# A change to a kernel

A Trainium2 kernel in Tile. Each change is traced through the code before it is run; then its result is given, and at the end why.

## The inputs

From the reference program:

~~~python
kernel_name = 'mk_cond_seq_d2_seqx_r4_2b03b8'
~~~

The reference program's inputs, by name, type and shape:

~~~text
x: float32 [32, 64, 512]
pos_BxS: int32 [32, 64]
cond_2048: float32 [32, 512]
L0_cond_ln1_w: float32 [512]
L0_cond_ln1_tw: float32 [512, 512]
L0_cond_ln2_w: float32 [512]
L0_cond_ln2_tw: float32 [512, 512]
L0_cond_Wq: float32 [512, 512]
L0_cond_Wk: float32 [64, 512]
L0_cond_Wv: float32 [64, 512]
L0_cond_Wo: float32 [512, 512]
L0_cond_Wg: float32 [2048, 512]
L0_cond_Wu: float32 [2048, 512]
L0_cond_Wd: float32 [512, 2048]
L1_cond_W_ada: float32 [1024, 512]
L1_cond_b_ada: float32 [1024]
L1_cond_Wq: float32 [512, 512]
L1_cond_Wkd: float32 [128, 512]
L1_cond_Wku: float32 [128, 128]
L1_cond_Wvu: float32 [128, 128]
L1_cond_Wo: float32 [512, 512]
~~~

## The kernel

This version passes the check below. Parts that the changes do not touch are left out, as marked.

~~~python
from contextlib import ExitStack
import numpy as np
import concourse.bass as bass
import concourse.tile as tile
from concourse import mybir
from concourse._compat import with_exitstack
from concourse.masks import make_identity
F32 = mybir.dt.float32
I32 = mybir.dt.int32
AF = mybir.ActivationFunctionType
ALU = mybir.AluOpType
AX = mybir.AxisListType
PSUM = bass.MemoryType.PSUM
P = 128
B, S, D = 32, 64, 512
T = B * S
KC = D // P
UT = 256
US = UT // S
NU = T // UT
HT = UT // 2
FF = 2048
NP = FF // P // 2
HD0, HALF0 = 64, 32
HD1, HALF1 = 32, 16
NKV1 = 4
LAT = 128
# ... lines 28 to 36 left out
TURN = (0.15911865234375, 3.628432750701904e-05, 6.4192136051133275e-09, 1.4247115856860781e-12)
ROUND = 12582912.0
WARM = 11
TWO_PI = float(np.nextafter(np.float32(2 * np.pi), np.float32(0)))
C_COND, C_VECS, C_CS1, C_MASK, C_FREQ = 0, KC * B, KC * B + 16, KC * B + 16 + 2 * S, KC * B + 20 + 2 * S
C_ALL = C_FREQ + 1
class Job:
    def __init__(self, pieces, total=1.0, rank=0):
        self.pieces, self.total, self.rank = pieces, total, rank
        self.done, self.ready = 0.0, 0.0
class Order:
    def __init__(self):
        self.now = 0.0
    def run(self, jobs, until=(), width=99):
        waiting = [j for j in jobs if j.rank > 0]
        live = [j for j in jobs if j.rank <= 0]
        while True:
            while waiting and sum(j.rank > 0 for j in live) < width:
                live.append(waiting.pop(0))
            if not live or (until and not any(j in live + waiting for j in until)):
                return live + waiting
            able = [j for j in live if j.ready <= self.now] or [min(live, key=lambda j: j.ready)]
            job = min(able, key=lambda j: (max(j.rank, 0), j.done / j.total))
            self.now = max(self.now, job.ready)
            got = next(job.pieces, None)
            if got is None:
                live.remove(job)
                continue
            cost, latency = got
            self.now += cost
            job.done += cost
            job.ready = self.now + latency
@with_exitstack
def two_blocks(ctx: ExitStack, tc: tile.TileContext, a: dict, out: bass.AP):
    nc = tc.nc
    const = ctx.enter_context(tc.tile_pool(name="const", bufs=1))
    wk = ctx.enter_context(tc.tile_pool(name="wk", bufs=2))
    dram = ctx.enter_context(tc.tile_pool(name="dram", bufs=1, space=bass.MemoryType.DRAM))
    psum = ctx.enter_context(tc.tile_pool(name="psum", bufs=2, space=PSUM))
    BANKS = {"at": 2, "gu": 2, "acc": 4}
    def bank(tag, name):
        return psum.tile([P, 512], F32, tag=tag, name=name, bufs=BANKS[tag])
    homes = {"now": ("at",), "n": 0}
    def abank(name):
        tags = homes["now"]
        homes["n"] += 1
        return bank(tags[homes["n"] % len(tags)], name)
    def fixed(tag, shape, dtype=F32):
        return const.tile(shape, dtype, tag=tag, name=tag)
    def work(tag, shape, name, bufs=2):
        return wk.tile(shape, F32, tag=tag, name=name, bufs=bufs)
    ident = fixed("ident", [P, P])
# ... lines 89 to 92 left out
    for _ in range(WARM):
        nc.tensor.matmul(idle[:, :P], ones, ones, start=True, stop=True)
    spread = fixed("spread", [P, US, P])
    nc.gpsimd.memset(spread, 0.0)
    for q in range(US):
        rows = slice(q * HALF0, (q + 1) * HALF0)
        block = ident[rows, rows].unsqueeze(1).to_broadcast([HALF0, 4, HALF0])
        nc.gpsimd.tensor_copy(spread[rows, q].rearrange("p (q f) -> p q f", f=HALF0), block)
    sign_of = fixed("sign_of", [P, 1])
    nc.vector.memset(sign_of[:64], 1.0)
    nc.vector.memset(sign_of[64:], -1.0)
    eps0 = fixed("eps0", [P, 1])
    nc.gpsimd.memset(eps0, EPS0)
    eps1 = fixed("eps1", [P, 1])
    nc.gpsimd.memset(eps1, EPS1)
    quarter = fixed("quarter", [P, 1])
    nc.gpsimd.memset(quarter, float(np.float32(np.pi / 2)))
    small = fixed("small", [P, C_ALL])
    nc.sync.dma_start(small, a["small"])
    condT = small[:, C_COND:C_VECS].rearrange("p (k b) -> p k b", b=B)
    vecs = small[:, C_VECS:C_CS1]
    cs1 = small[:, C_CS1:C_MASK].rearrange("p (w s) -> p w s", s=S)
    kmask = small[:, C_MASK:C_FREQ]
    freq = small[:, C_FREQ:C_ALL]
    kblk0 = [fixed(f"kblk0{i}", [P, US, 2, S]) for i in range(2)]
    vblk0 = [fixed(f"vblk0{i}", [P, US, 2, S]) for i in range(2)]
    vblk1 = [fixed(f"vblk1{i}", [P, US, 2, 2 * HD1]) for i in range(2)]
    s0a = fixed("s0a", [P, KC, B])
    s0b = fixed("s0b", [P, KC, B])
    s1 = fixed("s1", [P, KC, B])
    t1 = fixed("t1", [P, KC, B])
    angle = fixed("angle", [P, 2, NU * S])
    wqkv = fixed("wqkv", [P, KC, 640])
    wo0 = fixed("wo0", [P, KC, D])
    wq1 = fixed("wq1", [P, KC, D])
# ... lines 128 to 131 left out
    XB = 5
    def load_x(u):
        xt = work("x", [P, KC, UT], f"x_{u}", XB)
        nc.sync.dma_start(xt, a["x"][u])
        x_units[u] = xt
    MW = 4
    OF = {"P1": (4, "B11"), "P6": (1, "T2"), "P5": (0, "T1"), "P7": (2, "T3")}
    OF |= {"P2": (5, "B21"), "P3": (3, "B22"), "P4": (6, "T4")}
    kept = [dram.tile([P, 4, 2 * P], F32, tag=f"sums{i}", name=f"sums{i}") for i in range(3 * NP)]
# ... lines 141 to 146 left out
    def load_sets(upto):
        for n in range(len(sets), min(upto, len(sequence))):
            m, q = sequence[n]
            i = 3 * (q % NP) + m
            t = work("mw", [P, 7, 2 * P], f"set_{n}", MW)
            nc.sync.dma_start(t[:, 4:7], a["wmlp"][i][:, 0:3])
            if q < NP:
                odd[n] = work("a21", [P, 2 * P], f"a21_{n}", 2)
                nc.sync.dma_start(odd[n], a["wmlp"][i][:, 3])
            else:
                nc.sync.dma_start(t[:, 0:4], kept[i])
            sets[n] = t
    def combine(n):
        if n < len(sequence) and sequence[n][1] < NP:
            t, a21 = sets[n], odd[n]
            e = nc.gpsimd if n < 2 else nc.vector
            e.tensor_tensor(t[:, 0], a21, t[:, 6], ALU.add)
            e.tensor_tensor(t[:, 1], t[:, 0], t[:, 4], ALU.subtract)
            e.tensor_tensor(t[:, 2], t[:, 4], a21, ALU.subtract)
            nc.gpsimd.tensor_tensor(t[:, 3], t[:, 5], t[:, 1], ALU.subtract)
    def done_with(m, q):
        n = place[m, q]
        if q < NP:
            nc.sync.dma_start(kept[3 * (q % NP) + m], sets[n][:, 0:4])
        load_sets(n + 1 + MW)
    mods = []
    def load_mod(i):
        mods.append([])
        for j, tag in enumerate((("mw", "mw"), ("mw", "mw"), ("h2", "h2"), ("sq", "kb1"))[i]):
            bufs = {"mw": MW, "h2": 2}.get(tag, 1)
            t = work(tag, [P, KC, D // 2], f"mod_{i}_{j}", bufs)
            nc.sync.dma_start(t, a["mod"][i][:, :, j * 256 : (j + 1) * 256])
            mods[i] += [t[:, :, c * P : (c + 1) * P] for c in range(2)]
    load_mod(0)
    load_x(0)
    positions = []
    def load_positions(u0):
        t = work("pos", [P, 2 * S], f"pos_{u0}", 1).bitcast(I32)
        nc.sync.dma_start(t, a["pos"][:, u0 * S : (u0 + 2) * S])
        positions.append(t)
# ... lines 187 to 191 left out
    def modulation(i):
        dst = (s0a, s0b, s1, t1)[i]
        ps = abank(f"ps_mod{i}")
        for k in range(KC):
            for c in range(KC):
                nc.tensor.matmul(
                    ps[c * B : (c + 1) * B, :P],
                    condT[:, k, :],
                    mods[i][c][:, k, :],
                    start=(k == 0),
                    stop=(k == KC - 1),
                )
        rows = work("latT1", [P, UT], f"rows_{i}", 1)[:, :P]
        nc.vector.tensor_copy(rows, ps[:, :P])
        yield 1.2, 0.5
# ... lines 207 to 217 left out
    def angles(u0):
        cols = slice(u0 * S, (u0 + 2) * S)
        def some(tag, name, cols=512, bufs=2):
            return work(tag, [P, cols], f"{name}_{u0}", bufs)[:, : 2 * S]
        posi = positions.pop()
        posf, sign = some("u", "posf"), some("v", "sign")
        ang, lo, hi, prod = some("p0", "ang"), some("p0", "lo"), some("pT0", "hi", 512, 1), some("r0", "prod", UT, 1)
        acc, rnd = angle[:, 0, cols], angle[:, 1, cols]
        nc.vector.tensor_copy(posf, posi)
        nc.vector.tensor_scalar(sign, posf, 0.0, None, ALU.is_ge)
        nc.vector.tensor_scalar(sign, sign, 2.0, -1.0, ALU.mult, ALU.add)
        nc.vector.tensor_tensor(posf, posf, sign, ALU.mult)
        nc.vector.tensor_scalar(ang, posf, freq, None, ALU.mult)
        nc.vector.scalar_tensor_tensor(lo, ang, 4097.0, ang, ALU.mult, ALU.subtract)
        nc.vector.scalar_tensor_tensor(hi, ang, 4097.0, lo, ALU.mult, ALU.subtract)
        nc.vector.tensor_tensor(lo, ang, hi, ALU.subtract)
        def fraction(dst, src):
            nc.vector.tensor_scalar(rnd, src, ROUND, ROUND, ALU.add, ALU.subtract)
            nc.vector.tensor_tensor(dst, src, rnd, ALU.subtract)
        first = True
        for piece, turn in ((hi, 0), (hi, 1), (lo, 0), (hi, 2), (lo, 1)):
            nc.vector.tensor_scalar(prod, piece, TURN[turn], None, ALU.mult)
            if first:
                fraction(acc, prod)
                first = False
            else:
                fraction(prod, prod)
                nc.vector.tensor_tensor(acc, acc, prod, ALU.add)
        nc.vector.scalar_tensor_tensor(acc, lo, TURN[2], acc, ALU.mult, ALU.add)
        nc.vector.scalar_tensor_tensor(acc, ang, TURN[3], acc, ALU.mult, ALU.add)
        fraction(prod, acc)
        nc.vector.tensor_scalar(lo, prod, 0.25, None, ALU.add)
        fraction(hi, lo)
        nc.scalar.activation(acc, hi, AF.Sin, scale=TWO_PI)
        nc.scalar.activation(rnd, prod, AF.Sin, scale=TWO_PI)
        nc.vector.tensor_tensor(rnd, rnd, sign, ALU.mult)
        if u0 + 2 < NU:
            load_positions(u0 + 2)
    def first_angles(u):
        cols = slice(u * S, (u + 1) * S)
        big = work("hc", [P, 768], f"turns_{u}")
        prods = big[:, : 5 * S].rearrange("p (k c) -> p k c", c=S)
        rnds = big[:, 5 * S : 10 * S].rearrange("p (k c) -> p k c", c=S)
        posf, f = big[:, 10 * S : 11 * S], big[:, 11 * S :]
        few = work("u", [P, 512], f"few_{u}").rearrange("p (k c) -> p k c", c=S)
        ang, lo, hi, acc, size, sign, sine = (few[:, k] for k in range(7))
        nc.vector.tensor_copy(posf, positions[0][:, cols])
        nc.scalar.activation(ang, posf, AF.Abs, scale=freq)
        nc.vector.scalar_tensor_tensor(lo, ang, 4097.0, ang, ALU.mult, ALU.subtract)
        nc.vector.scalar_tensor_tensor(hi, ang, 4097.0, lo, ALU.mult, ALU.subtract)
        nc.vector.tensor_tensor(lo, ang, hi, ALU.subtract)
        nc.scalar.activation(sign, posf, AF.Sign)
        for k, (piece, turn) in enumerate(((hi, 0), (hi, 1), (hi, 2), (lo, 0), (lo, 1))):
            nc.scalar.mul(prods[:, k], piece, TURN[turn])
        nc.vector.tensor_scalar(rnds, prods, ROUND, ROUND, ALU.add, ALU.subtract)
        nc.vector.tensor_tensor(prods, prods, rnds, ALU.subtract)
        nc.vector.tensor_reduce(acc, prods.rearrange("p k c -> p c k"), AX.X, ALU.add)
        nc.vector.scalar_tensor_tensor(acc, lo, TURN[2], acc, ALU.mult, ALU.add)
        nc.vector.scalar_tensor_tensor(acc, ang, TURN[3], acc, ALU.mult, ALU.add)
        nc.vector.tensor_scalar(rnds[:, 0], acc, ROUND, ROUND, ALU.add, ALU.subtract)
        nc.vector.tensor_tensor(f, acc, rnds[:, 0], ALU.subtract)
        nc.scalar.activation(size, f, AF.Abs)
        nc.scalar.activation(angle[:, 0, cols], size, AF.Sin, scale=-TWO_PI, bias=quarter)
        nc.scalar.activation(sine, f, AF.Sin, scale=TWO_PI)
        nc.vector.tensor_tensor(angle[:, 1, cols], sine, sign, ALU.mult)
    def spread_out(ps, of):
        for b in range(US):
            nc.tensor.matmul(ps[..., b, :], spread[:, b], of, start=True, stop=True)
    def tables(u, r):
        ps = abank(f"tab_{u}").rearrange("p (i b s) -> p i b s", i=2, s=S)
        spread_out(ps, angle[:, :, u * S : (u + 1) * S])
        cs = work("cs", [P, 2, UT], f"cs_{u}", 1)
        cos, sin = cs[:, 0], cs[:, 1]
        ps = ps.rearrange("p i b s -> p i (b s)")
        nc.vector.tensor_tensor(cos, ps[:, 0], r, ALU.mult)
        nc.vector.scalar_tensor_tensor(sin, ps[:, 1], sign_of, r, ALU.mult, ALU.mult)
        return cos, sin
# ... lines 295 to 301 left out
        ps = abank(f"tab_{u}").rearrange("p (i b s) -> p i b s", i=2, s=S)
# ... lines 303 to 306 left out
        ps = ps.rearrange("p i b s -> p i (b s)")
# ... lines 308 to 312 left out
    def per_seq(s, u):
        return s[:, :, US * u : US * (u + 1)].unsqueeze(3).to_broadcast([P, KC, US, S])
    def by_seq(ap):
        return ap.rearrange("p c (b s) -> p c b s", s=S)
    def all_chunks(row):
        return row.unsqueeze(1).to_broadcast([P, KC, UT])
    RING = {"h": 2, "p": 2, "pT1": 2}
    def space(room, tag, columns, name):
        if tag in room:
            return room[tag].pop(0)[:, :columns]
        return work(tag + room["ring"], [P, columns], f"{name}", RING.get(tag, RING.get(tag + room["ring"], 1)))
    def tile4(room, tag, name):
        return space(room, tag, KC * UT, name).rearrange("p (c t) -> p c t", t=UT)
    def total_of(room, t, name):
        total = space(room, "tot", UT, f"tot_{name}")
        nc.gpsimd.tensor_tensor(t[:, 0:2], t[:, 0:2], t[:, 2:4], ALU.add)
        nc.gpsimd.tensor_tensor(total, t[:, 0], t[:, 1], ALU.add)
        return total
    def mean_of(parts, name):
        ps = abank(name)
        for k, part in enumerate(parts):
            nc.tensor.matmul(ps[:, :UT], ones, part, start=(k == 0), stop=(k == len(parts) - 1))
        return ps[:, :UT]
    def inverse_root(mean, eps, r):
        nc.scalar.activation(r, mean, AF.Sqrt, bias=eps)
        nc.vector.reciprocal(r, r)
    def root_by_quarters(parts, eps, r, name):
        ps = abank(name)
        for k, part in enumerate(parts):
            for b in range(US):
                nc.tensor.matmul(
                    ps[b * HALF0 : (b + 1) * HALF0, :S],
                    ones[:, :HALF0],
                    part[:, b * S : (b + 1) * S],
                    start=(k == 0),
                    stop=(k == len(parts) - 1),
                )
        inverse_root(ps[:, :S], eps, r)
    def root_row(parts, eps, room, name):
        r = space(room, "r", UT, f"r_{name}")[:, :S]
        root_by_quarters(parts, eps, r, f"qs_{name}")
        pr = abank(f"row_{name}")[:, :UT]
        spread_out(pr.rearrange("p (b s) -> p b s", s=S), r)
        return pr
    def rms(u, s, h, room, name):
        x = x_units[u]
        lean = "lean" in room
        sq = tile4(room, "h", f"sq_{name}") if lean else work("sq", [P, KC, UT], f"sq_{name}", 1)
# ... lines 361 to 379 left out
    def by_row(h, r):
        nc.vector.tensor_tensor(h, h, all_chunks(r), ALU.mult)
    def project(ps, w, cols, h):
        for k in range(KC):
            nc.tensor.matmul(ps, w[:, k, cols], h[:, k, :], start=(k == 0), stop=(k == KC - 1))
    def rotate(dst, src, cos, sin, shape, name):
        rows = dst.shape[0]
        half = rows // 2
        lo, hi = slice(0, half), slice(half, rows)
        u, v = (work(tag, [P, 512], f"{tag}_{name}") for tag in "uv")
        def cut(t, r):
            t = t[r, : shape[1] * shape[2]]
            return t.rearrange("p (c t) -> p c t", t=shape[2])
        every = slice(0, rows)
        nc.vector.tensor_tensor(cut(u, every), src[every], cos, ALU.mult)
        nc.vector.tensor_tensor(cut(v, lo), src[hi], sin[hi], ALU.mult)
        nc.vector.tensor_tensor(cut(v, hi), src[lo], sin[lo], ALU.mult)
        nc.gpsimd.tensor_tensor(dst, cut(u, every), cut(v, every), ALU.add)
    def softmax(sc, scale, name, p):
        heads = [P, 8, S]
        s3 = sc.rearrange("p (h k) -> p h k", k=S)
        mx = work("mx", [P, 8], f"mx_{name}", 2)
        nc.vector.tensor_reduce(mx, s3, AX.X, ALU.max)
        p3 = p.rearrange("p (h k) -> p h k", k=S)
        nc.vector.tensor_tensor(p3, s3, mx.unsqueeze(2).to_broadcast(heads), ALU.subtract)
        nc.scalar.activation(p, p, AF.Exp, scale=scale)
        sm = work("sm", [P, 8], f"sm_{name}", 2)
        nc.vector.tensor_reduce(sm, p3, AX.X, ALU.add)
        nc.vector.reciprocal(sm, sm)
        nc.gpsimd.tensor_tensor(p3, p3, sm.unsqueeze(2).to_broadcast(heads), ALU.mult)
        return p
    def turned(p, name, pT):
        pp = abank(f"pp_{name}").rearrange("p (c t) -> p c t", c=KC)
        for c in range(KC):
            nc.tensor.transpose(pp[:, c, :], p[:, c * P : (c + 1) * P], ident)
        nc.scalar.copy(pT, pp.rearrange("p c t -> p (c t)"))
        return pT
    def output(u, cT, w, name, last=False):
        x = x_units[u]
        for h in range(2):
            po = abank(f"po_{name}_{h}").rearrange("p (c t) -> p c t", c=2)
            for c in range(2):
                o = 2 * h + c
                project(po[:, c], w, slice(o * P, (o + 1) * P), cT)
            part = slice(2 * h, 2 * h + 2)
            nc.vector.tensor_tensor(x[:, part], x[:, part], po, ALU.add)
            yield 3.4, 2.0 * h
            if last:
                nc.sync.dma_start(out[u][:, part], x[:, part])
    mlp_in = {}
    def attention0(u, room, early=None, late=None):
        kb, vb = kblk0[u % 2], vblk0[u % 2]
        lean = "lean" in room
# ... lines 433 to 443 left out
        qT = tile4(room, "qT", f"qT0_{u}")
        def query(i):
            q = abank(f"q0_{u}_{i}").rearrange("p (c t) -> p c t", c=2)
            for c in range(2):
                project(q[:, c], wqkv, slice((2 * i + c) * P, (2 * i + c + 1) * P), h)
            two = [P, 2, UT]
            rotate(
                qT[:, 2 * i : 2 * i + 2],
                q,
                cos.unsqueeze(1).to_broadcast(two),
                sin.unsqueeze(1).to_broadcast(two),
                two,
                f"q0_{u}_{i}",
            )
        query(0)
        yield 3.4, 0.0
        kv = abank(f"kv0_{u}")
        project(kv[:, :UT], wqkv, slice(D, D + P), h)
        ku = work("u", [P, 512], f"ku_{u}")[:HD0, :UT]
        kw = work("v", [P, 512], f"kw_{u}")[:HD0, :UT]
        a_, b_ = slice(0, HALF0), slice(HALF0, HD0)
        nc.vector.tensor_tensor(ku, kv[:HD0, :UT], cos[:HD0], ALU.mult)
        nc.vector.tensor_tensor(kw[a_], kv[b_, :UT], sin[HD0 : HD0 + HALF0], ALU.mult)
        nc.vector.tensor_tensor(kw[b_], kv[a_, :UT], sin[a_], ALU.mult)
        vT = work("vT", [P, US, 2, S], f"vT_{u}", 1)
        twice = [HD0, US, 2, S]
        nc.vector.tensor_tensor(
            vT[HD0:],
            kv[HD0:, :UT].rearrange("p (b s) -> p b s", s=S).unsqueeze(2).to_broadcast(twice),
            r[HD0:].rearrange("p (b s) -> p b s", s=S).unsqueeze(2).to_broadcast(twice),
            ALU.mult,
        )
        if lean:
            nc.vector.tensor_tensor(ku, ku, kw, ALU.add)
        for i, part in enumerate((a_, b_)):
            for hh in range(2):
                to = slice((2 * i + hh) * HALF0, (2 * i + hh + 1) * HALF0)
                if lean:
                    nc.scalar.copy(kb[to, :, hh, :], ku[part].rearrange("p (b s) -> p b s", s=S))
                    continue
                ins = [t[part].rearrange("p (b s) -> p b s", s=S) for t in (ku, kw)]
                nc.vector.tensor_tensor(kb[to, :, hh, :], *ins, ALU.add)
        yield 1.7, 0.0
        query(1)
        yield 3.4, 0.0
# ... lines 489 to 491 left out
        for i in range(2):
            rows = slice(i * S, (i + 1) * S)
            nc.scalar.copy(vb[rows, :, i, :], vt[rows, :, :HD0])
        yield 0.3, 4.5
        ps = []
        for t in range(2):
            sc = abank(f"sc0_{u}_{t}")
            for c in range(KC):
                for b in range(2):
                    rows = slice(b * S, (b + 1) * S)
                    cols = slice((2 * t + b) * S, (2 * t + b + 1) * S)
                    nc.tensor.matmul(
                        sc[rows, c * P : (c + 1) * P],
                        qT[:, c, cols],
                        kb[:, 2 * t + b].rearrange("p h k -> p (h k)"),
                        start=True,
                        stop=True,
                    )
            ps.append(softmax(sc, HD0**-0.5, f"0_{u}_{t}", space(room, "p", 512, f"p0_{u}_{t}")))
            yield 1.0, (5.0 if "lean" in room else 7.0) * t
        cT = tile4(room, "h", f"cT0_{u}")
        for t in range(2):
            pT = turned(ps[t], f"0_{u}_{t}", space(room, "pT", 512, f"pT0_{u}_{t}")).rearrange("p (c t) -> p c t", c=KC)
            yield 0.5, 1.2
            cx = abank(f"cx0_{u}_{t}").rearrange("p (b c s) -> p b c s", b=2, c=KC)
            for b in range(2):
                nc.tensor.matmul(
# ... lines 519 to 544 left out
    def attention1(u, room):
        vb = room.get("vb", vblk1[u % 2])
        x = x_units[u]
        lean = "lean" in room
# ... lines 549 to 558 left out
        sq = tile4(room, "h", f"sq1_{u}") if lean else work("sq", [P, KC, UT], f"sq1_{u}", 1)
        for part in (slice(0, 2), slice(2, 4)) if lean else (slice(0, 4),):
# ... lines 561 to 572 left out
        for part in (slice(0, 2), slice(2, 4)) if lean else (slice(0, 4),):
# ... lines 574 to 583 left out
        qT = tile4(room, "qT", f"qT1_{u}")
        cos, sin = cs1[:, 0, :], cs1[:, 1, :]
        def query(i):
            q = abank(f"q1_{u}_{i}")
            for c in range(2):
                project(q[:, c * UT : (c + 1) * UT], wq1, slice((2 * i + c) * P, (2 * i + c + 1) * P), h)
            many = [P, 2 * US, S]
            rotate(
                qT[:, 2 * i : 2 * i + 2].rearrange("p c (b s) -> p (c b) s", s=S),
                q.rearrange("p (c s) -> p c s", s=S),
                cos.unsqueeze(1).to_broadcast(many),
                sin.unsqueeze(1).to_broadcast(many),
                many,
                f"q1_{u}_{i}",
            )
        query(0)
        yield 3.4, 0.0
        kv = abank(f"kv1_{u}")
# ... lines 602 to 613 left out
            few,
            f"k1_{u}",
        )
        kb = space(room, "kb", KC * UT, f"kb1_{u}").rearrange("p (b g s) -> p b g s", b=US, g=NKV1)
        wide = [P, US, NKV1, S]
        mask = kmask.unsqueeze(1).unsqueeze(3).to_broadcast(wide)
        nc.gpsimd.tensor_tensor(kb, kr.unsqueeze(2).to_broadcast(wide), mask, ALU.mult)
        for t in range(2):
            for b in range(2):
# ... lines 623 to 629 left out
        query(1)
        yield 3.4, 4.5
        cT = tile4(room, "h", f"cT1_{u}")
        def scores(t, h_):
            sc = abank(f"sc1_{u}_{t}_{h_}")
            for j in range(2):
                for b in range(2):
                    cols = slice((2 * t + b) * S, (2 * t + b + 1) * S)
                    nc.tensor.matmul(
                        sc[b * S : (b + 1) * S, j * 256 : (j + 1) * 256],
                        qT[:, 2 * h_ + j, cols],
                        kb[:, 2 * t + b].rearrange("p g k -> p (g k)"),
                        start=True,
                        stop=True,
                    )
            name = f"1_{u}_{t}_{h_}"
            return softmax(sc, HD1**-0.5, name, space(room, "p", 512, f"p{name}"))
        def context(t, ps):
            pTs = []
            for h_ in range(2):
                name = f"1_{u}_{t}_{h_}"
                pT = turned(ps[h_], name, space(room, "pT", 512, f"pT{name}"))
                pTs.append(pT.rearrange("p (j m t) -> p j m t", j=2, m=2))
                yield 0.5, 1.2 * h_
            cx = abank(f"cx1_{u}_{t}").rearrange("p (b c s) -> p b c s", b=2, c=KC)
            for h_ in range(2):
                for b in range(2):
                    for m in range(2):
                        nc.tensor.matmul(
                            cx[m * S : (m + 1) * S, b, 2 * h_ : 2 * h_ + 2, :],
                            vb[:, 2 * t + b, m, :],
                            pTs[h_][:, :, m, b * S : (b + 1) * S],
                            start=True,
                            stop=True,
                        )
            to = cT[:, :, t * P : (t + 1) * P].rearrange("p c (b s) -> p b c s", s=S)
            for b in range(2):
                nc.scalar.copy(to[:, b], cx[:, b])
            yield 1.0, 1.5 * t
        ps = []
        for t in range(2):
            for h_ in range(2):
                ps.append(scores(t, h_))
                yield 1.0, 0.0 if lean and not t else (5.0 if lean else 7.0) * h_
            if not lean:
                yield from context(t, ps[-2:])
        if lean:
            yield from context(0, ps[:2])
            yield from context(1, ps[2:])
        yield from output(u, cT, wo1, f"1_{u}", True)
    finished = set()
    acts = {}
    def product(ps, p, w, b, start=False, stop=False):
        slot, of = OF[p]
        for k in range(2):
            nc.tensor.matmul(
                ps, w[:, slot, k * P : (k + 1) * P], b[of][:, k], start=start and k == 0, stop=k == 1, skip_group_check=True
            )
# ... lines 688 to 690 left out
        ps = bank("gu", f"gu_{m}_{q}").rearrange("p (r t) -> p r t", t=HT)
# ... lines 692 to 702 left out
    def last_products(m, q, ps, u2, c):
        w, b = sets[place[m, q]], mlp_in[q // NP]
        for i, p in ((0, "P2"), (2, "P3"), (3, "P4")):
            product(ps[:, i], p, w, b, stop=p == "P4")
        nc.vector.tensor_tensor(
            c.rearrange("p (a b) t -> p a b t", b=2)[:, :, 1],
            ps[:, 2:4],
            u2.unsqueeze(1).to_broadcast([P, 2, HT]),
            ALU.add,
        )
        done_with(m, q)
    def gated(q, ps, c, gate):
        act = work("act", [P, 4, HT], f"act_{q}")
        nc.vector.tensor_tensor(act[:, 0], gate[:, 0], ps[:, 0], ALU.mult)
        nc.gpsimd.tensor_tensor(act[:, 1:4], gate[:, 1:4], c[:, 1:4], ALU.mult)
        td = work("td", [P, 4, HT], f"td_{q}")
        nc.gpsimd.tensor_tensor(td[:, 0:2], act[:, 1:3], act[:, 0:2], ALU.subtract)
        nc.gpsimd.tensor_tensor(td[:, 2], act[:, 2], td[:, 0], ALU.subtract)
        nc.gpsimd.tensor_tensor(td[:, 3], act[:, 3], td[:, 2], ALU.subtract)
        of = {"B11": act[:, 0], "B22": act[:, 2], "B21": act[:, 3]}
        acts[q] = of | {"T1": td[:, 0], "T3": td[:, 1], "T2": td[:, 2], "T4": td[:, 3]}
    SEVEN = ("P1", "P6", "P5", "P7", "P2", "P3", "P4")
    sums_of = {}
    def down(q):
        u = q // NP
        if q % NP == 0:
            banks = [bank("acc", f"down_{u}_{i}").rearrange("p (r c t) -> p r c t", r=2, t=HT) for i in range(4)]
            sums_of[u] = {p: banks[i // 2][:, i % 2] for i, p in enumerate(SEVEN)}
        w, b = sets[place[2, q]], acts[q]
        for i, p in enumerate(SEVEN):
            slot, of = OF[p]
            for c in range(2):
                nc.tensor.matmul(
                    sums_of[u][p][:, c],
                    w[:, slot, c * P : (c + 1) * P],
                    b[of],
                    start=q % NP == 0 and i % 2 == 0 and c == 0,
                    stop=q % NP == NP - 1 and (i % 2 == 1 or p == "P4") and c == 1,
                )
            if i == 3:
                yield 1.8, 0.0
        combine(place[2, q] + 2)
        done_with(2, q)
        if q % NP == NP - 1:
            x, s_ = x_units[u], sums_of[u]
            low, high = slice(0, HT), slice(HT, UT)
            x11, x12, x21, x22 = (x[:, r_, c_] for r_ in (slice(0, 2), slice(2, 4)) for c_ in (low, high))
            e, u2, w2 = (work("ev", [P, 2, HT], f"ev{i}_{u}", 3) for i in range(3))
            nc.scalar.copy(e, s_["P1"])
            nc.vector.tensor_tensor(u2, e, s_["P6"], ALU.add)
            nc.vector.tensor_tensor(w2, u2, s_["P5"], ALU.add)
            for to, own, more in (
                (x11, "P2", e), (x12, "P3", w2), (x22, "P7", w2), (x21, "P7", u2), (x21, "P4", None)
            ):
                nc.vector.tensor_tensor(to, to, s_[own], ALU.add)
                if more is not None:
                    nc.gpsimd.tensor_tensor(to, to, more, ALU.add)
            finished.add(u)
# ... lines 761 to 778 left out
    A0, A1, M = 27.0, 24.0, 74.0
    order = Order()
    def other_mods():
        for i in range(1, 4):
            yield from modulation(i)
            if i == 1:
                load_sets(MW)
    def early():
        first_angles(0)
        first_angles(1)
        positions.pop()
        load_positions(2)
        for z in (kblk0[0], vblk0[0], kblk0[1], vblk0[1], *vblk1):
            nc.gpsimd.memset(z, 0.0)
    def second(u, room=None):
        room = room or {"ring": "1"}
        while u not in finished:
            yield 0.0, 1.0
        yield from attention1(u, room)
        if u + XB < NU:
            load_x(u + XB)
    everywhere = ("at", "gu", "acc", "acc")
    homes["now"] = everywhere
    for _ in modulation(0):
# ... lines 803 to 805 left out
    load_mod(3)
    head = [
        Job(attention0(0, {"ring": "0", "lean": True}, early), A0, 1),
        Job(attention0(1, {"ring": "1", "lean": True}, late=lambda: angles(2)), A0, 2),
    ]
    others = Job(other_mods(), 5.4, 3)
    rest = order.run([*head, others], until=(head[0],))
    if others in rest:
# ... lines 814 to 823 left out
    def behind():
        for u in range(6):
            yield from second(u)
# ... lines 827 to 830 left out
        must = [now]
# ... lines 832 to 841 left out
    homes["now"] = everywhere
    def spare(tag, cols, name, bufs=2):
        return work(tag, [P, cols], f"own_{name}", bufs)
    nc.gpsimd.memset(vblk0[0], 0.0)
    two = [spare("h2", 1024, f"h2{i}") for i in range(2)]
    few = spare("cs", 512, "few", 1)
    sixth = {
        "ring": "0",
        "lean": True,
        "vb": vblk1[0],
        "p": [t[:, j * 512 : (j + 1) * 512] for t in two for j in range(2)],
        "latT": [few[:, :UT]],
        "kr": [few[:, UT:]],
        "kb": [spare("x", 1024, "kb6", XB)],
    }
    big = [spare("mw", 1792, f"mw{j}", MW) for j in range(4)]
    seventh = {
        "ring": "-",
# ... lines 860 to 864 left out
        "r": [big[0][:, 1536:]],
        "p": [spare(tag, 512, f"{tag}{i}") for tag in ("gate", "act") for i in range(2)],
        "pT": [big[1][:, 1024:1536], big[2][:, 1024:1536]] * 2,
        "qT": [big[2][:, :1024]],
        "kb": [big[3][:, :1024]],
    }
    last = down(NU * NP - 1)
    tail = [Job(second(6 + i, room), A1, 2 + i) for i, room in enumerate((sixth, seventh))]
    order.run([*rest, Job(last, 3.0, 1), *tail])
def _lay(w):
    return np.ascontiguousarray(w.T.reshape(-1, P, w.shape[0]).transpose(1, 0, 2))
def _quarters(w, down):
    if down:
        q = w.reshape(2, 2 * P, 2, NP, P).transpose(3, 4, 0, 2, 1)
    else:
        q = w.reshape(2, NP, P, 2, 2, P).transpose(1, 5, 0, 3, 4, 2)
    return q.reshape(NP, P, 4, 2 * P)[:, :, [0, 1, 3, 2]]
def _column(v):
    return v.reshape(-1, P).T
def kernel(**inputs):
    import concourse.bacc as bacc
    from concourse.bass_utils import run_bass_kernel_spmd as run
    i = {k: np.asarray(v) for k, v in inputs.items()}
    wq0 = i["L0_cond_Wq"].reshape(4, 2, 2, HALF0, D).transpose(0, 2, 1, 3, 4).reshape(D, D)
    wq1 = i["L1_cond_Wq"].reshape(NKV1, 4, 2, HALF1, D).transpose(1, 2, 0, 3, 4).reshape(D, D)
    wku = i["L1_cond_Wku"].reshape(NKV1, 2, HALF1, LAT).transpose(1, 0, 2, 3).reshape(P, LAT)
    wo1 = i["L1_cond_Wo"].reshape(D, NKV1, 4, HD1).transpose(0, 2, 1, 3).reshape(D, D)
    f1 = 1.0 / 10000.0 ** (np.arange(0, HD1, 2) / HD1)
    e1 = f1[np.arange(P) % HALF1][:, None] * np.arange(S)[None, :]
    sign = np.where(np.arange(P) < 64, 1.0, -1.0)[:, None]
    cs1 = np.concatenate([np.cos(e1), sign * np.sin(e1)], 1).astype(np.float32)
    mask = (np.arange(P)[:, None] % 64 // HALF1 == np.arange(NKV1)).astype(np.float32)
    freq = np.tile(np.array(INV_FREQ0, np.float32), 4)[:, None]
    lay_mod = np.concatenate([_lay(i[k]) for k in ("L0_cond_ln1_tw", "L0_cond_ln2_tw", "L1_cond_W_ada")], 2)
    by_unit = i["x"].reshape(NU, UT, KC, P).transpose(0, 3, 2, 1)
    arrays = {
        "x": np.ascontiguousarray(by_unit),
        "pos": np.repeat(i["pos_BxS"].reshape(NU, US, S).transpose(1, 0, 2).reshape(US, 1, NU * S), HALF0, 1).reshape(P, NU * S),
        "small": np.concatenate(
            [
# ... lines 905 to 908 left out
                cs1,
                mask,
                freq,
            ],
            1,
        ),
        "mod": np.ascontiguousarray(lay_mod.reshape(P, KC, 4, D).transpose(2, 0, 1, 3)),
        "wqkv": _lay(np.concatenate([wq0, i["L0_cond_Wk"], i["L0_cond_Wv"]], 0)),
        "wo0": _lay(i["L0_cond_Wo"]),
        "wmlp": np.stack(
            [_quarters(i[k], k == "L0_cond_Wd") for k in ("L0_cond_Wg", "L0_cond_Wu", "L0_cond_Wd")], 1
        ).reshape(3 * NP, P, 4, 2 * P),
# ... lines 921 to 927 left out
    aps = {
        k: nc.dram_tensor(f"in_{k}", v.shape, mybir.dt.from_np(v.dtype), kind="ExternalInput").ap()
        for k, v in arrays.items()
    }
    out = nc.dram_tensor("out_x", (NU, P, KC, UT), F32, kind="ExternalOutput").ap()
# ... lines 933 to 937 left out
~~~

## The check

Each version is built for the chip and then run in the instruction-level simulator with its race detector on. The run must end, and the outputs must be finite and agree with the reference within bounds. A version can fail by a data race, a semaphore race, a deadlock, NaN or inf, wrong values, a read of memory that it has not written, or a refusal by the build. The simulator fills memory that was never written with NaN and refuses most reads of bytes that still belong to an earlier tile. Tile gives a tile its slot at its first write; tiles of one tag take their slots in the order in which the code first writes them, while other ready work may be reordered; a deadlock over slots is found when the kernel is built. The race detector takes semaphore waits and drains, with what follows from them, as order. Queue order serves between TensorE's matmuls and transposes, except in the row-tile case below; on another engine it does not order a compute instruction's write after an earlier compute instruction's read, whatever the distance. It also counts as data races, when nothing orders them, two engines on one PSUM bank and 32-partition quadrant, reads included; two matmuls from different row tiles of one tiling mode into one bank and quadrant; and two Pool instructions in which different Q7 cores both read or both write the same 16 partitions, the cores being counted from each operand's start partition. A wait on an engine's compute instruction covers its earlier compute instructions. Most reads of SBUF or PSUM bytes last written under another tensor's name are refused, padding included.

## Change 1, to the kernel above

~~~diff
--- before.py
+++ after.py
@@ -38,8 +38,9 @@
 ROUND = 12582912.0
 WARM = 11
 TWO_PI = float(np.nextafter(np.float32(2 * np.pi), np.float32(0)))
-C_COND, C_VECS, C_CS1, C_MASK, C_FREQ = 0, KC * B, KC * B + 16, KC * B + 16 + 2 * S, KC * B + 20 + 2 * S
-C_ALL = C_FREQ + 1
+C_COND, C_VECS, C_CS1, C_MASK, C_FREQ = 0, KC * B, KC * B + 16, KC * B + 16 + 2 * S, KC * B + 18 + 2 * S
+C_SIGN, C_ALL = C_FREQ + 1, C_FREQ + 2
+OTHER = [(i + HALF1) % 32 for i in range(32)]
 class Job:
     def __init__(self, pieces, total=1.0, rank=0):
         self.pieces, self.total, self.rank = pieces, total, rank
@@ -96,11 +97,10 @@
     nc.gpsimd.memset(spread, 0.0)
     for q in range(US):
         rows = slice(q * HALF0, (q + 1) * HALF0)
-        block = ident[rows, rows].unsqueeze(1).to_broadcast([HALF0, 4, HALF0])
-        nc.gpsimd.tensor_copy(spread[rows, q].rearrange("p (q f) -> p q f", f=HALF0), block)
-    sign_of = fixed("sign_of", [P, 1])
-    nc.vector.memset(sign_of[:64], 1.0)
-    nc.vector.memset(sign_of[64:], -1.0)
+        for i in range(2):
+            block = ident[rows, rows][:, i * HALF1 : (i + 1) * HALF1].unsqueeze(1).unsqueeze(1)
+            to = spread[rows, q].rearrange("p (r a h f) -> p r a h f", r=2, a=2, h=2)[:, :, i]
+            nc.gpsimd.tensor_copy(to, block.to_broadcast([HALF0, 2, 2, HALF1]))
     eps0 = fixed("eps0", [P, 1])
     nc.gpsimd.memset(eps0, EPS0)
     eps1 = fixed("eps1", [P, 1])
@@ -113,8 +113,9 @@
     vecs = small[:, C_VECS:C_CS1]
     cs1 = small[:, C_CS1:C_MASK].rearrange("p (w s) -> p w s", s=S)
     kmask = small[:, C_MASK:C_FREQ]
-    freq = small[:, C_FREQ:C_ALL]
-    kblk0 = [fixed(f"kblk0{i}", [P, US, 2, S]) for i in range(2)]
+    freq = small[:, C_FREQ:C_SIGN]
+    sign_of = small[:, C_SIGN:C_ALL]
+    kblk0 = [fixed(f"kblk0{i}", [P, US, S]) for i in range(2)]
     vblk0 = [fixed(f"vblk0{i}", [P, US, 2, S]) for i in range(2)]
     vblk1 = [fixed(f"vblk1{i}", [P, US, 2, 2 * HD1]) for i in range(2)]
     s0a = fixed("s0a", [P, KC, B])
@@ -171,12 +172,16 @@
         load_sets(n + 1 + MW)
     mods = []
     def load_mod(i):
-        mods.append([])
-        for j, tag in enumerate((("mw", "mw"), ("mw", "mw"), ("h2", "h2"), ("sq", "kb1"))[i]):
-            bufs = {"mw": MW, "h2": 2}.get(tag, 1)
-            t = work(tag, [P, KC, D // 2], f"mod_{i}_{j}", bufs)
-            nc.sync.dma_start(t, a["mod"][i][:, :, j * 256 : (j + 1) * 256])
-            mods[i] += [t[:, :, c * P : (c + 1) * P] for c in range(2)]
+        mods.append({})
+        for j, tag in enumerate((("mw", "mw"), ("mw", "mw"), ("h2", "h2"), ("sq", "td"))[i]):
+            bufs = {"sq": 1, "mw": MW}.get(tag, 2)
+            some = KC // 2 if tag == "td" else KC
+            for k0 in range(0, KC, some):
+                t = work(tag, [P, some, D // 2], f"mod_{i}_{j}_{k0}", bufs)
+                nc.sync.dma_start(t, a["mod"][i][:, k0 : k0 + some, j * 256 : (j + 1) * 256])
+                for k in range(some):
+                    for c in range(2):
+                        mods[i][2 * j + c, k0 + k] = t[:, k, c * P : (c + 1) * P]
     load_mod(0)
     load_x(0)
     positions = []
@@ -197,7 +202,7 @@
                 nc.tensor.matmul(
                     ps[c * B : (c + 1) * B, :P],
                     condT[:, k, :],
-                    mods[i][c][:, k, :],
+                    mods[i][c, k],
                     start=(k == 0),
                     stop=(k == KC - 1),
                 )
@@ -221,7 +226,9 @@
             return work(tag, [P, cols], f"{name}_{u0}", bufs)[:, : 2 * S]
         posi = positions.pop()
         posf, sign = some("u", "posf"), some("v", "sign")
-        ang, lo, hi, prod = some("p0", "ang"), some("p0", "lo"), some("pT0", "hi", 512, 1), some("r0", "prod", UT, 1)
+        both = work("p0", [P, 2, 512], f"ang_lo_{u0}", 1)
+        ang, lo = both[:, 0, : 2 * S], both[:, 1, : 2 * S]
+        hi, prod = some("pT0", "hi", 512, 1), some("r0", "prod", UT, 1)
         acc, rnd = angle[:, 0, cols], angle[:, 1, cols]
         nc.vector.tensor_copy(posf, posi)
         nc.vector.tensor_scalar(sign, posf, 0.0, None, ALU.is_ge)
@@ -316,7 +323,7 @@
         return ap.rearrange("p c (b s) -> p c b s", s=S)
     def all_chunks(row):
         return row.unsqueeze(1).to_broadcast([P, KC, UT])
-    RING = {"h": 2, "p": 2, "pT1": 2}
+    RING = {"h": 2, "p1": 2, "pT1": 2}
     def space(room, tag, columns, name):
         if tag in room:
             return room[tag].pop(0)[:, :columns]
@@ -383,31 +390,25 @@
         for k in range(KC):
             nc.tensor.matmul(ps, w[:, k, cols], h[:, k, :], start=(k == 0), stop=(k == KC - 1))
     def rotate(dst, src, cos, sin, shape, name):
-        rows = dst.shape[0]
-        half = rows // 2
-        lo, hi = slice(0, half), slice(half, rows)
-        u, v = (work(tag, [P, 512], f"{tag}_{name}") for tag in "uv")
-        def cut(t, r):
-            t = t[r, : shape[1] * shape[2]]
-            return t.rearrange("p (c t) -> p c t", t=shape[2])
-        every = slice(0, rows)
-        nc.vector.tensor_tensor(cut(u, every), src[every], cos, ALU.mult)
-        nc.vector.tensor_tensor(cut(v, lo), src[hi], sin[hi], ALU.mult)
-        nc.vector.tensor_tensor(cut(v, hi), src[lo], sin[lo], ALU.mult)
-        nc.gpsimd.tensor_tensor(dst, cut(u, every), cut(v, every), ALU.add)
-    def softmax(sc, scale, name, p):
+        u, v = (
+            work(tag, [P, 512], f"{tag}_{name}")[:, : shape[1] * shape[2]].rearrange("p (c t) -> p c t", t=shape[2])
+            for tag in "uv"
+        )
+        nc.vector.tensor_tensor(v, src, sin, ALU.mult)
+        nc.vector.tensor_tensor(u, src, cos, ALU.mult)
+        nc.vector.stream_shuffle(v, v, OTHER)
+        nc.gpsimd.tensor_tensor(dst, u, v, ALU.add)
+    def softmax(sc, scale, name, p3):
         heads = [P, 8, S]
         s3 = sc.rearrange("p (h k) -> p h k", k=S)
         mx = work("mx", [P, 8], f"mx_{name}", 2)
         nc.vector.tensor_reduce(mx, s3, AX.X, ALU.max)
-        p3 = p.rearrange("p (h k) -> p h k", k=S)
         nc.vector.tensor_tensor(p3, s3, mx.unsqueeze(2).to_broadcast(heads), ALU.subtract)
-        nc.scalar.activation(p, p, AF.Exp, scale=scale)
+        nc.scalar.activation(p3, p3, AF.Exp, scale=scale)
         sm = work("sm", [P, 8], f"sm_{name}", 2)
         nc.vector.tensor_reduce(sm, p3, AX.X, ALU.add)
         nc.vector.reciprocal(sm, sm)
         nc.gpsimd.tensor_tensor(p3, p3, sm.unsqueeze(2).to_broadcast(heads), ALU.mult)
-        return p
     def turned(p, name, pT):
         pp = abank(f"pp_{name}").rearrange("p (c t) -> p c t", c=KC)
         for c in range(KC):
@@ -461,10 +462,9 @@
         project(kv[:, :UT], wqkv, slice(D, D + P), h)
         ku = work("u", [P, 512], f"ku_{u}")[:HD0, :UT]
         kw = work("v", [P, 512], f"kw_{u}")[:HD0, :UT]
-        a_, b_ = slice(0, HALF0), slice(HALF0, HD0)
+        nc.vector.tensor_tensor(kw, kv[:HD0, :UT], sin[:HD0], ALU.mult)
         nc.vector.tensor_tensor(ku, kv[:HD0, :UT], cos[:HD0], ALU.mult)
-        nc.vector.tensor_tensor(kw[a_], kv[b_, :UT], sin[HD0 : HD0 + HALF0], ALU.mult)
-        nc.vector.tensor_tensor(kw[b_], kv[a_, :UT], sin[a_], ALU.mult)
+        nc.vector.stream_shuffle(kw, kw, OTHER)
         vT = work("vT", [P, US, 2, S], f"vT_{u}", 1)
         twice = [HD0, US, 2, S]
         nc.vector.tensor_tensor(
@@ -473,16 +473,9 @@
             r[HD0:].rearrange("p (b s) -> p b s", s=S).unsqueeze(2).to_broadcast(twice),
             ALU.mult,
         )
-        if lean:
-            nc.vector.tensor_tensor(ku, ku, kw, ALU.add)
-        for i, part in enumerate((a_, b_)):
-            for hh in range(2):
-                to = slice((2 * i + hh) * HALF0, (2 * i + hh + 1) * HALF0)
-                if lean:
-                    nc.scalar.copy(kb[to, :, hh, :], ku[part].rearrange("p (b s) -> p b s", s=S))
-                    continue
-                ins = [t[part].rearrange("p (b s) -> p b s", s=S) for t in (ku, kw)]
-                nc.vector.tensor_tensor(kb[to, :, hh, :], *ins, ALU.add)
+        ku, kw = (t.rearrange("p (b s) -> p b s", s=S) for t in (ku, kw))
+        nc.vector.tensor_tensor(kb[:HD0], ku, kw, ALU.add)
+        nc.scalar.copy(kb[HD0:], kb[:HD0])
         yield 1.7, 0.0
         query(1)
         yield 3.4, 0.0
@@ -493,25 +486,29 @@
             rows = slice(i * S, (i + 1) * S)
             nc.scalar.copy(vb[rows, :, i, :], vt[rows, :, :HD0])
         yield 0.3, 4.5
-        ps = []
+        p = space(room, "p", 1024, f"p0_{u}").rearrange("p (c r k) -> p c r k", r=2, k=S)
+        banks = [abank(f"sc0_{u}_{r}") for r in range(2)]
         for t in range(2):
-            sc = abank(f"sc0_{u}_{t}")
             for c in range(KC):
+                n = KC * t + c
                 for b in range(2):
-                    rows = slice(b * S, (b + 1) * S)
                     cols = slice((2 * t + b) * S, (2 * t + b + 1) * S)
-                    nc.tensor.matmul(
-                        sc[rows, c * P : (c + 1) * P],
-                        qT[:, c, cols],
-                        kb[:, 2 * t + b].rearrange("p h k -> p (h k)"),
-                        start=True,
-                        stop=True,
-                    )
-            ps.append(softmax(sc, HD0**-0.5, f"0_{u}_{t}", space(room, "p", 512, f"p0_{u}_{t}")))
-            yield 1.0, (5.0 if "lean" in room else 7.0) * t
+                    for r, sc in enumerate(banks):
+                        of = slice(r * HD0, (r + 1) * HD0)
+                        nc.tensor.matmul(
+                            sc[b * S : (b + 1) * S, n * S : (n + 1) * S],
+                            qT[of, c, cols],
+                            kb[of, 2 * t + b],
+                            start=True,
+                            stop=True,
+                        )
+        for r, sc in enumerate(banks):
+            softmax(sc, HD0**-0.5, f"0_{u}_{r}", p[:, :, r])
+        yield 1.1, 6.0 if lean else 9.0
+        p = p.rearrange("p (t c) r k -> p t (c r k)", t=2)
         cT = tile4(room, "h", f"cT0_{u}")
         for t in range(2):
-            pT = turned(ps[t], f"0_{u}_{t}", space(room, "pT", 512, f"pT0_{u}_{t}")).rearrange("p (c t) -> p c t", c=KC)
+            pT = turned(p[:, t], f"0_{u}_{t}", space(room, "pT", 512, f"pT0_{u}_{t}")).rearrange("p (c t) -> p c t", c=KC)
             yield 0.5, 1.2
             cx = abank(f"cx0_{u}_{t}").rearrange("p (b c s) -> p b c s", b=2, c=KC)
             for b in range(2):
@@ -614,8 +611,8 @@
             few,
             f"k1_{u}",
         )
-        kb = space(room, "kb", KC * UT, f"kb1_{u}").rearrange("p (b g s) -> p b g s", b=US, g=NKV1)
-        wide = [P, US, NKV1, S]
+        kb = space(room, "kb", 2 * UT, f"kb1_{u}").rearrange("p (b g s) -> p b g s", b=US, g=2)
+        wide = [P, US, 2, S]
         mask = kmask.unsqueeze(1).unsqueeze(3).to_broadcast(wide)
         nc.gpsimd.tensor_tensor(kb, kr.unsqueeze(2).to_broadcast(wide), mask, ALU.mult)
         for t in range(2):
@@ -630,52 +627,56 @@
         query(1)
         yield 3.4, 4.5
         cT = tile4(room, "h", f"cT1_{u}")
-        def scores(t, h_):
-            sc = abank(f"sc1_{u}_{t}_{h_}")
-            for j in range(2):
+        def scores(t):
+            banks = [abank(f"sc1_{u}_{t}_{m}") for m in range(2)]
+            for j in range(4):
                 for b in range(2):
                     cols = slice((2 * t + b) * S, (2 * t + b + 1) * S)
+                    for m, sc in enumerate(banks):
+                        of = slice(m * 64, (m + 1) * 64)
+                        nc.tensor.matmul(
+                            sc[b * S : (b + 1) * S, j * P : (j + 1) * P],
+                            qT[of, j, cols],
+                            kb[of, 2 * t + b].rearrange("p g k -> p (g k)"),
+                            start=True,
+                            stop=True,
+                        )
+            ps = []
+            for m, sc in enumerate(banks):
+                name = f"1_{u}_{t}_{m}"
+                ps.append(space(room, "p", 512, f"p{name}"))
+                softmax(sc, HD1**-0.5, name, ps[-1].rearrange("p (h k) -> p h k", k=S))
+            return ps
+        def context(t, ps):
+            pTs = []
+            for m in range(2):
+                name = f"1_{u}_{t}_{m}"
+                pT = turned(ps[m], name, space(room, "pT", 512, f"pT{name}"))
+                pTs.append(pT.rearrange("p (j t) -> p j t", j=4))
+                yield 0.5, 1.2 * m
+            cx = abank(f"cx1_{u}_{t}").rearrange("p (b c s) -> p b c s", b=2, c=KC)
+            for b in range(2):
+                for m in range(2):
                     nc.tensor.matmul(
-                        sc[b * S : (b + 1) * S, j * 256 : (j + 1) * 256],
-                        qT[:, 2 * h_ + j, cols],
-                        kb[:, 2 * t + b].rearrange("p g k -> p (g k)"),
+                        cx[m * S : (m + 1) * S, b],
+                        vb[:, 2 * t + b, m, :],
+                        pTs[m][:, :, b * S : (b + 1) * S],
                         start=True,
                         stop=True,
                     )
-            name = f"1_{u}_{t}_{h_}"
-            return softmax(sc, HD1**-0.5, name, space(room, "p", 512, f"p{name}"))
-        def context(t, ps):
-            pTs = []
-            for h_ in range(2):
-                name = f"1_{u}_{t}_{h_}"
-                pT = turned(ps[h_], name, space(room, "pT", 512, f"pT{name}"))
-                pTs.append(pT.rearrange("p (j m t) -> p j m t", j=2, m=2))
-                yield 0.5, 1.2 * h_
-            cx = abank(f"cx1_{u}_{t}").rearrange("p (b c s) -> p b c s", b=2, c=KC)
-            for h_ in range(2):
-                for b in range(2):
-                    for m in range(2):
-                        nc.tensor.matmul(
-                            cx[m * S : (m + 1) * S, b, 2 * h_ : 2 * h_ + 2, :],
-                            vb[:, 2 * t + b, m, :],
-                            pTs[h_][:, :, m, b * S : (b + 1) * S],
-                            start=True,
-                            stop=True,
-                        )
             to = cT[:, :, t * P : (t + 1) * P].rearrange("p c (b s) -> p b c s", s=S)
             for b in range(2):
                 nc.scalar.copy(to[:, b], cx[:, b])
             yield 1.0, 1.5 * t
         ps = []
         for t in range(2):
-            for h_ in range(2):
-                ps.append(scores(t, h_))
-                yield 1.0, 0.0 if lean and not t else (5.0 if lean else 7.0) * h_
+            ps.append(scores(t))
+            yield 0.9, (0.0, 6.0)[t] if lean else 9.0
             if not lean:
-                yield from context(t, ps[-2:])
+                yield from context(t, ps[t])
         if lean:
-            yield from context(0, ps[:2])
-            yield from context(1, ps[2:])
+            yield from context(0, ps[0])
+            yield from context(1, ps[1])
         yield from output(u, cT, wo1, f"1_{u}", True)
     finished = set()
     acts = {}
@@ -788,7 +789,7 @@
         first_angles(1)
         positions.pop()
         load_positions(2)
-        for z in (kblk0[0], vblk0[0], kblk0[1], vblk0[1], *vblk1):
+        for z in (*vblk0, *vblk1):
             nc.gpsimd.memset(z, 0.0)
     def second(u, room=None):
         room = room or {"ring": "1"}
@@ -806,7 +807,7 @@
     load_mod(3)
     head = [
         Job(attention0(0, {"ring": "0", "lean": True}, early), A0, 1),
-        Job(attention0(1, {"ring": "1", "lean": True}, late=lambda: angles(2)), A0, 2),
+        Job(attention0(1, {"ring": "1", "lean": True, "p": [work("pw", [P, 1024], "p0_1", 1)]}, late=lambda: angles(2)), A0, 2),
     ]
     others = Job(other_mods(), 5.4, 3)
     rest = order.run([*head, others], until=(head[0],))
@@ -845,6 +846,7 @@
     nc.gpsimd.memset(vblk0[0], 0.0)
     two = [spare("h2", 1024, f"h2{i}") for i in range(2)]
     few = spare("cs", 512, "few", 1)
+    extra = spare("x", 1024, "kb6", XB)
     sixth = {
         "ring": "0",
         "lean": True,
@@ -852,7 +854,8 @@
         "p": [t[:, j * 512 : (j + 1) * 512] for t in two for j in range(2)],
         "latT": [few[:, :UT]],
         "kr": [few[:, UT:]],
-        "kb": [spare("x", 1024, "kb6", XB)],
+        "kb": [extra[:, :512]],
+        "pT": [extra[:, 512:], spare("pT0", 512, "pT6", 1)] * 2,
     }
     big = [spare("mw", 1792, f"mw{j}", MW) for j in range(4)]
     seventh = {
@@ -866,7 +869,7 @@
         "p": [spare(tag, 512, f"{tag}{i}") for tag in ("gate", "act") for i in range(2)],
         "pT": [big[1][:, 1024:1536], big[2][:, 1024:1536]] * 2,
         "qT": [big[2][:, :1024]],
-        "kb": [big[3][:, :1024]],
+        "kb": [big[3][:, :512]],
     }
     last = down(NU * NP - 1)
     tail = [Job(second(6 + i, room), A1, 2 + i) for i, room in enumerate((sixth, seventh))]
@@ -885,15 +888,16 @@
     import concourse.bacc as bacc
     from concourse.bass_utils import run_bass_kernel_spmd as run
     i = {k: np.asarray(v) for k, v in inputs.items()}
-    wq0 = i["L0_cond_Wq"].reshape(4, 2, 2, HALF0, D).transpose(0, 2, 1, 3, 4).reshape(D, D)
-    wq1 = i["L1_cond_Wq"].reshape(NKV1, 4, 2, HALF1, D).transpose(1, 2, 0, 3, 4).reshape(D, D)
-    wku = i["L1_cond_Wku"].reshape(NKV1, 2, HALF1, LAT).transpose(1, 0, 2, 3).reshape(P, LAT)
+    wq0 = i["L0_cond_Wq"].reshape(8, 2, 2, HALF1, D).transpose(0, 2, 1, 3, 4).reshape(D, D)
+    wk0 = i["L0_cond_Wk"].reshape(2, 2, HALF1, D).transpose(1, 0, 2, 3).reshape(HD0, D)
+    wq1 = i["L1_cond_Wq"].reshape(NKV1, 4, HD1, D).transpose(1, 0, 2, 3).reshape(D, D)
+    wku = i["L1_cond_Wku"]
     wo1 = i["L1_cond_Wo"].reshape(D, NKV1, 4, HD1).transpose(0, 2, 1, 3).reshape(D, D)
     f1 = 1.0 / 10000.0 ** (np.arange(0, HD1, 2) / HD1)
     e1 = f1[np.arange(P) % HALF1][:, None] * np.arange(S)[None, :]
-    sign = np.where(np.arange(P) < 64, 1.0, -1.0)[:, None]
+    sign = np.where(np.arange(P) % 32 < HALF1, 1.0, -1.0)[:, None].astype(np.float32)
     cs1 = np.concatenate([np.cos(e1), sign * np.sin(e1)], 1).astype(np.float32)
-    mask = (np.arange(P)[:, None] % 64 // HALF1 == np.arange(NKV1)).astype(np.float32)
+    mask = (np.arange(P)[:, None] % 64 // HD1 == np.arange(2)).astype(np.float32)
     freq = np.tile(np.array(INV_FREQ0, np.float32), 4)[:, None]
     lay_mod = np.concatenate([_lay(i[k]) for k in ("L0_cond_ln1_tw", "L0_cond_ln2_tw", "L1_cond_W_ada")], 2)
     by_unit = i["x"].reshape(NU, UT, KC, P).transpose(0, 3, 2, 1)
@@ -909,11 +913,12 @@
                 cs1,
                 mask,
                 freq,
+                sign,
             ],
             1,
         ),
         "mod": np.ascontiguousarray(lay_mod.reshape(P, KC, 4, D).transpose(2, 0, 1, 3)),
-        "wqkv": _lay(np.concatenate([wq0, i["L0_cond_Wk"], i["L0_cond_Wv"]], 0)),
+        "wqkv": _lay(np.concatenate([wq0, wk0, i["L0_cond_Wv"]], 0)),
         "wo0": _lay(i["L0_cond_Wo"]),
         "wmlp": np.stack(
             [_quarters(i[k], k == "L0_cond_Wd") for k in ("L0_cond_Wg", "L0_cond_Wu", "L0_cond_Wd")], 1
~~~

### Trace

1. The diff, hunk by hunk.
 - Constants: `C_FREQ` moves two columns down, and `C_SIGN` and `OTHER` are added.
 - `spread`: two copies per sequence instead of one. `sign_of` becomes a column of `small`, and `kblk0` loses its head axis.
 - `load_mod`: dict keyed by (c, k); tag `kb1` is replaced by two half tiles of tag `td`.
 - `angles`: one `p0` tile of 1024 floats. `RING` keeps only `p1` at 2, so `p0` has 1.
 - `rotate`: a shuffle replaces the cross-partition products. `softmax` takes a 3-D AP.
 - `attention0`: key path, one `p` tile, and scores from 64-row tiles into two banks.
 - `attention1`: `kb` halves; scores and context are re-indexed.
 - Memsets of `kblk0` go. Rooms gain `pw`, and `sixth` gains `pT`.
 - Host: layouts of wq0, wk0, wq1, wku, sign and mask.

2. Columns of `small`. KC*B = 128, so vecs start at 128, cs1 at 144, mask at 272, freq at 274 and sign at 275, giving C_ALL = 276. The host mask now has 2 columns (`== np.arange(2)`), then freq, then sign. The order agrees, and `sign_of` is written by the DMA of `small`.

3. Does the rotation pair the right rows in layer 0? wq0 goes from (head, half, a, f16) to (head, a, half, f16), so partition = r*64 + a*32 + half*16 + f. The partner is 16 away within 32 partitions, which is `OTHER`. In `spread`, the view "(r a h f)" with a = i takes ident columns i*16..i*16+15. Output partition r,a,h,f therefore receives frequency a*16+f from row q*32+a*16+f. The shapes [32,2,2,16] match on both sides. The host sign is +1 for p%32 < 16. A first-half source gives x1*sin and moves to the second half; a second-half source gives -x2*sin and moves to the first. Correct.

4. Key rows: wk0 is (a, half, f16), the same 64-row pattern, with V after it. `kw` uses `sin[:HD0]`, and the sum goes to `kb[:HD0]`, shape [64,4,64]. Then `nc.scalar.copy(kb[HD0:], kb[:HD0])` fills the other 64 partitions. Is any byte of `kblk0` unwritten now that its memset is gone? The tile is [P,US,S], and the two writes cover all 128 partitions and 256 columns before the score matmuls. Closed by those two lines.

5. Shuffle legality. `stream_shuffle(v, v, OTHER)` works on fp32 in SBUF over 128 or 64 partitions, with one 32-entry permutation per quadrant. The Trainium skill's VectorE page lists STREAM_SHUFFLE on fp32 in SBUF at 1×. Each input column gives the same output column, so in-place use reads its column before writing it. The preceding product on the same engine writes `v`, and Tile tracks that dependency by access. The Pool add of `u` and `v` starts at partition 0 and follows by a tracked dependency. No PSUM operand reaches Pool.

6. Score matmuls of `attention0`. K is rows 0–63 for r=0 and 64–127 for r=1; outputs are partitions b*64. Do two row tiles meet in one bank and quadrant? The loop `for r, sc in enumerate(banks)` sends r=0 to banks[0] and r=1 to banks[1], two live PSUM tiles. The PSUM page makes different row tiles in one bank a collision; here each row tile owns its bank. Columns n*64 with n = 0, 3, 7 end at 64, 256 and 512, inside 2 KiB. Each matmul is start and stop, so clearing bits harms nothing.

7. Bank supply. With `homes["now"]` at ("at",), both `at` slots are taken by the pair. The transpose of V before it is evacuated by `nc.scalar.copy(vb...)`, and there is no yield between the allocation of the pair and both softmaxes, so no third `at` tile falls between. The pair frees without needing another `at` bank. The same holds in `scores(t)`.

8. Values through `p`. The view is (c r k) with c = 4t+c, and softmax writes `p[:, :, r]`, [128,8,64]. Merging to (t)(c r k) gives 512 contiguous columns per t. Transposed chunk c has rows r*64+k, which matches `vb[rows, :, i, :]`, with head 2c+r. The context after it is partly left out; its operand keeps the earlier layout, because the old columns were c*P + hh*64 + k.

9. Layer 1. wq1 rows become (j, n, d), so chunk j has kv head n at n*32. m selects n = 2m, 2m+1. The mask p%64//32 == g leaves kv head 2m+g in block g. Score columns are j*128 + g*64 + k, and transposed rows are (g,k). The old chunk 2j+m had these rows too, so the `vb` blocks fit. `cx[m*S:(m+1)*S, b]` is [64,4,64] and the moving operand [128,4,64], N=256. wo1 is (j,n,d). wku unpermuted gives n*32+d, with partner 16 away. cs1 uses the same sign pattern.

10. Does the single `p0` slot deadlock? `p0` users printed: `ang_lo` and `p0_u` in ring 0. Formerly two 512-float slots served ps[0], ps[1], ang and lo, and `p0_u` now occupies both halves as one. Its release needs only the transposes of both t; `angles` is emitted without a yield. If `angles` were emitted between a softmax and the second transpose, its `hi` in `pT0` would precede the `pT0` copies, and a wait chain might form through bank order. The call of `late` is in left-out lines, so this cannot be followed. The old ang and lo waited for the same two halves. Nothing printed forms a cycle.

11. Job 1's `p` is popped once, from `pw` (1024 floats). `sixth` pops four `p`, one `kb` and four `pT`; `[extra[:, 512:], pT6] * 2` supplies them. Reuse in the second context is a tracked write after the PE reads. `extra` is 1024 floats of tag `x`, the same tag and number of tiles as before. `seventh` slices kb to 512, which suffices.

12. `load_mod(3)`: `sq` holds [P,4,256]; `td` holds two tiles [P,2,256] = 512 floats, equal to `gated`'s [P,4,128], with 2 buffers. Keys (2j+c, k0+k) cover c 0–3 and k 0–3. Does `gated` write `td` before `modulation(3)` has read it? The slot release waits for those matmuls, which need only `condT`, the tile and a bank. The lines finishing `others` are partly left out.

13. Space: `pw` adds 4096 bytes. `kb1` drops 2048, `kblk0` drops 2 × 1024, and `p0` and `p1` stay. Net growth is about zero.

14. Weighing: no certain fault was found. The riskiest new access is the pair of row tiles writing scores at once, closed by `banks = [abank(...) for r in range(2)]`. What remains open is slot order around `p0`, `pT0` and `td` in left-out lines. The version is expected to pass, with deadlock as the leading alternative.

Verdict before the run: it passes the check (chance of passing: 79 in 100).

### Result

The version passed the check.

## Why change 1 passed

A near version deadlocked:

~~~text
DeadlockException: Deadlock detected!
Tile pT1_6_0_1_9019 (needed by I-9025, InstTensorCopy from kernel.py::412) is waiting for a slot of tag 'pT0' of pool 'wk' (bufs=1); all of that tag's slots are held by pT1_6_0_0_9012.
If the tiles on a line above must be live at the same time, raise bufs= for their tag or give some of them another tag.
  line 932, in kernel: with tile.TileContext(nc) as tc:
~~~

From that version to this one:

~~~diff
--- before.py
+++ after.py
@@ -173,10 +173,14 @@
     mods = []
     def load_mod(i):
-        mods.append([])
-        for j, tag in enumerate((("mw", "mw"), ("mw", "mw"), ("h2", "h2"), ("sq", "pw"))[i]):
-            bufs = {"mw": MW, "h2": 2}.get(tag, 1)
-            t = work(tag, [P, KC, D // 2], f"mod_{i}_{j}", bufs)
-            nc.sync.dma_start(t, a["mod"][i][:, :, j * 256 : (j + 1) * 256])
-            mods[i] += [t[:, :, c * P : (c + 1) * P] for c in range(2)]
+        mods.append({})
+        for j, tag in enumerate((("mw", "mw"), ("mw", "mw"), ("h2", "h2"), ("sq", "td"))[i]):
+            bufs = {"sq": 1, "mw": MW}.get(tag, 2)
+            some = KC // 2 if tag == "td" else KC
+            for k0 in range(0, KC, some):
+                t = work(tag, [P, some, D // 2], f"mod_{i}_{j}_{k0}", bufs)
+                nc.sync.dma_start(t, a["mod"][i][:, k0 : k0 + some, j * 256 : (j + 1) * 256])
+                for k in range(some):
+                    for c in range(2):
+                        mods[i][2 * j + c, k0 + k] = t[:, k, c * P : (c + 1) * P]
     load_mod(0)
     load_x(0)
@@ -199,5 +203,5 @@
                     ps[c * B : (c + 1) * B, :P],
                     condT[:, k, :],
-                    mods[i][c][:, k, :],
+                    mods[i][c, k],
                     start=(k == 0),
                     stop=(k == KC - 1),
@@ -843,4 +847,5 @@
     two = [spare("h2", 1024, f"h2{i}") for i in range(2)]
     few = spare("cs", 512, "few", 1)
+    extra = spare("x", 1024, "kb6", XB)
     sixth = {
         "ring": "0",
@@ -850,5 +855,6 @@
         "latT": [few[:, :UT]],
         "kr": [few[:, UT:]],
-        "kb": [spare("x", 1024, "kb6", XB)],
+        "kb": [extra[:, :512]],
+        "pT": [extra[:, 512:], spare("pT0", 512, "pT6", 1)] * 2,
     }
     big = [spare("mw", 1792, f"mw{j}", MW) for j in range(4)]
@@ -864,5 +870,5 @@
         "pT": [big[1][:, 1024:1536], big[2][:, 1024:1536]] * 2,
         "qT": [big[2][:, :1024]],
-        "kb": [big[3][:, :1024]],
+        "kb": [big[3][:, :512]],
     }
     last = down(NU * NP - 1)
~~~

The tightest place is `sixth`, unit 6's `attention1`. `context` makes both turned tiles before its `cx` matmuls. The new loop is `for b` outside `for m`, so by the written order the first tile is read at (b=0, m=0) and (b=1, m=0), with the second tile's read at (b=0, m=1) between. Both must be live together.

The near version gave `sixth` no "pT" list, so `space` fell to tag `pT0`, and `RING.get` yields 1 because `RING` lists `pT1` but not `pT0`. The message shows this: `pT1_6_0_1` waits for a `pT0` slot (bufs=1) held by `pT1_6_0_0`. The holder's last read likely stood behind a matmul that needs the waiter; the message does not name that matmul.

The passing lines are `"kb": [extra[:, :512]]` and `"pT": [extra[:, 512:], spare("pT0", 512, "pT6", 1)] * 2`. The halved `kb` leaves 512 floats of `extra` for one tile, and the single `pT0` slot holds the other. The four pops give each `context` both.

The kernel before the change also had no "pT" in `sixth`, but its `h_` loop was outermost, so all reads of the first tile preceded any of the second and one slot served. The deciding rule, that a tile waits while its tag's slots are held, comes from the message.

On a chip. No chip run of this version is shown, and a pass in the simulator leaves that open.

The trace in hindsight. The forecast was right. Step 11 came nearest: it counted four "pT" pops and named the list that supplies them. It never asked how many turned tiles are live at once, nor noticed that the `cx` loop order had changed, so it checked supply and reuse but not the actual risk. Step 14 put the riskiest access at the row tiles instead.

Step 1 is false in "`RING` keeps only `p1` at 2": the line also has `"h": 2` and `"pT1": 2`, three entries. Its conclusion that `p0` has 1 is true; `pT0`, which `RING` listed neither before nor after, has 1 as well.

The pass settles the doubts on `p0`, `pT0` and `td` for this build; steps 10 and 12 rested there partly on left-out lines.

To carry over. When a change reorders matmuls that read several tiles of one tag, recount how many must be live at once, for every room that picks a tag, against that tag's own slot count.
